# A change to a kernel

A Trainium2 kernel in Tile for eight cores. Each change is traced through the code before it is run; then its result is given, and at the end why.

## The inputs

From the reference program:

~~~python
kernel_name = 'mk_flamingo_gated_d1_seqx_r4_59f3fa'
~~~

The reference program's inputs, by name, type and shape, before any split over the cores:

~~~text
x: bfloat16 [4, 512, 512]
ctx_512: bfloat16 [4, 512, 128]
g_xattn: bfloat16 [1]
g_ffn: bfloat16 [1]
L0_xattn_W_k: bfloat16 [128, 128]
L0_xattn_b_k: bfloat16 [128]
L0_xattn_ln_gamma: bfloat16 [512]
L0_xattn_ln_beta: bfloat16 [512]
L0_ffn_gate_w: bfloat16 [512, 32]
L0_ffn_e_bias: bfloat16 [32]
L0_ffn_Wu: bfloat16 [32, 512, 256]
L0_ffn_Wd: bfloat16 [32, 256, 512]
L0_ffn_Wsu: bfloat16 [512, 1024]
L0_ffn_Wsd: bfloat16 [1024, 512]
~~~

## The kernel

This version passes the check below.

~~~python
from contextlib import ExitStack
import concourse.bass as bass
import concourse.tile as tile
from concourse import mybir
from concourse.libnrt import PhysicalAddress, get_dma_mask_from_physical, logical_to_physical_core_id
BF = mybir.dt.bfloat16
F32 = mybir.dt.float32
I32 = mybir.dt.int32
ALU = mybir.AluOpType
ACT = mybir.ActivationFunctionType
AX = mybir.AxisListType
ENG = mybir.EngineType
NT = 2
NE = 32
ME = 16
C = 32
DEPTH = 4
CAP = 32
MORE = -(-128 // CAP) - 1
PIECES = [(0, 0, 256), (0, 256, 512), (1, 0, 256), (1, 256, 512)]
TURNS = 32
W0, W1, W2 = 6, 2, 10
ISQ = 512 ** -0.5
def input_shard_spec():
    return {
        "x": (("core_a", "core_b"), "hbm", None),
        "ctx_512": (("core_a", "core_b"), None, None),
        "L0_ffn_Wu": ("hbm", None, None),
        "L0_ffn_Wd": ("hbm", None, None),
    }
def kernel(tc, ins, outs):
    nc = tc.nc
    V, S, G, T = nc.vector, nc.scalar, nc.gpsimd, nc.tensor
    x, ctx = ins["x"], ins["ctx_512"]
    out = outs[0]
    with (
        tc.sbuf_pool(name="sb", bufs=1) as sb,
        tc.psum_pool(name="ps", bufs=1) as ps,
        ExitStack() as es,
    ):
        def pt_(tag, shape, dt=F32, bufs=1):
            return ps.tile(shape, dt, name="p_" + tag, tag=tag, bufs=bufs)
        def mm(shape, dt=F32):
            return pt_("mm", shape, dt, 3)
        def hb_(shape, dt=F32):
            return pt_("up", shape, dt, 1)
        rhb = sb.tile([128, NT, 512], BF, name="rhb")
        rpk = sb.tile([128, 2, NT, ME], BF, name="rpk")
        rpt = sb.tile([128, NT, 512], BF, name="rpt")
        every = [sb.tile([128, 8, b - a], BF, name="every%d" % k) for k, (t, a, b) in enumerate(PIECES)]
        cc = es.enter_context(tc.collective(replica_groups=[list(range(8))],
                                            shared_outs=[rhb[:], rpk[:], rpt[:]] + [e[:] for e in every],
                                            sems=4 + 2 * len(PIECES)))
        def to_partner(dst, src, sem):
            for arm in tc.SwitchCoreId([ENG.Pool], n=256):
                d = logical_to_physical_core_id(arm.logical ^ 1, arm.node_id_4)
                pa = PhysicalAddress.from_phys(d)
                s = src(arm.logical % 2) if callable(src) else src
                cc.remote_dma(dst, s, remote_sem=cc.sems[sem], pid=pa.pnc, routing_id=pa.rid,
                              dma_engine_mask=get_dma_mask_from_physical(arm.pa.phys, d))
        xs = sb.tile([128, NT, 512], BF, name="xs")
        wk = sb.tile([128, 128], BF, name="wk")
        cx = sb.tile([128, 4, 128], BF, name="cx")
        gam = sb.tile([128, 512], BF, name="gam")
        bet = sb.tile([128, 512], BF, name="bet")
        ebi = sb.tile([128, NE], BF, name="ebi")
        gx = sb.tile([128, 2], BF, name="gx")
        gate = sb.tile([128, 4, NE], BF, name="gate")
        wsu = sb.tile([128, 4, 1024], BF, name="wsu")
        wsd = sb.tile([128, 8, 512], BF, name="wsd")
        wu = sb.tile([128, ME, 4, 256], BF, name="wu")
        wd = sb.tile([128, ME, 2, 512], BF, name="wd")
        nc.sync.dma_start(out=cx[:], in_=ctx[0].rearrange("(p c) d -> p c d", c=4))
        nc.scalar.dma_start(out=wk[:], in_=ins["L0_xattn_W_k"][:, :])
        nc.sync.dma_start(out=xs[:], in_=x[0].rearrange("(p t) d -> p t d", t=NT))
        nc.sync.dma_start(out=gam[:], in_=ins["L0_xattn_ln_gamma"][:].partition_broadcast(128))
        nc.sync.dma_start(out=gate[:], in_=ins["L0_ffn_gate_w"].rearrange("(c p) e -> p c e", p=128))
        nc.sync.dma_start(out=gx[:, 0:1], in_=ins["g_xattn"][:].partition_broadcast(128))
        nc.sync.dma_start(out=bet[:], in_=ins["L0_xattn_ln_beta"][:].partition_broadcast(128))
        nc.sync.dma_start(out=gx[:, 1:2], in_=ins["g_ffn"][:].partition_broadcast(128))
        nc.sync.dma_start(out=ebi[:], in_=ins["L0_ffn_e_bias"][:].partition_broadcast(128))
        wq = []
        def wload(o, i):
            d = nc.sync.dma_start(out=o, in_=i)
            if len(wq) >= DEPTH:
                tc.add_manual_dep(d.ins, wq[-DEPTH].ins.name,
                                  mybir.DependencyInfo(mybir.DependencyClass.Sync, mybir.DependencyReason.SCHED_ONLY),
                                  reason="bounded queue")
            wq.append(d)
        def load_quad(q):
            for e in range(4 * q, 4 * q + 4):
                wload(wu[:, e], ins["L0_ffn_Wu"][e].rearrange("(c p) i -> p c i", p=128))
            for e in range(4 * q, 4 * q + 4):
                wload(wd[:, e], ins["L0_ffn_Wd"][e].rearrange("(c p) h -> p c h", p=128))
        for c in range(4):
            wload(wsu[:, c], ins["L0_ffn_Wsu"][c * 128:(c + 1) * 128])
        load_quad(0)
        for c in range(4):
            wload(wsd[:, 2 * c:2 * c + 2], ins["L0_ffn_Wsd"][c * 256:(c + 1) * 256].rearrange("(c p) e -> p c e", p=128))
        for q in range(1, ME // 4):
            load_quad(q)
        es.enter_context(tc.manual_schedule(engines={ENG.PE, ENG.Activation, ENG.DVE}))
        warm = sb.tile([128, 1], F32, name="warm")
        mh = sb.tile([128, 1], F32, name="mh")
        onb = sb.tile([128, 512], BF, name="onb")
        ones = sb.tile([128, 128], F32, name="ones")
        idf = sb.tile([128, 128], F32, name="idf")
        idb = sb.tile([128, 128], BF, name="idb")
        tri = sb.tile([128, 128], BF, name="tri")
        iot = sb.tile([128, C, ME], BF, name="iot")
        gsp = sb.tile([128, NT, 8], F32, name="gsp")
        g8 = sb.tile([128, NT, 8], F32, name="g8")
        t8 = sb.tile([128, NT, 8], F32, name="t8")
        V.memset(onb[:], 1.0)
        V.memset(warm[:], 0.0)
        V.memset(mh[:], -0.5)
        V.memset(ones[:], 1.0)
        V.memset(gsp[:], -1.0e30)
        half = V.partition_id() % 2
        own_e, own_h = bass.ds(half * ME, ME), bass.ds(half, 1)
        G.affine_select(out=idb[:], in_=onb[:, 0:128], pattern=[[-1, 128]], base=0, channel_multiplier=1,
                        compare_op=ALU.is_equal, fill=0.0)
        G.affine_select(out=idf[:], in_=ones[:], pattern=[[-1, 128]], base=0, channel_multiplier=1,
                        compare_op=ALU.is_equal, fill=0.0)
        G.affine_select(out=tri[:], in_=onb[:, 0:128], pattern=[[1, 128]], base=0, channel_multiplier=-1,
                        compare_op=ALU.is_gt, fill=0.0)
        G.iota(iot[:], pattern=[[1, C], [0, ME]], base=1, channel_multiplier=0, allow_small_or_imprecise_dtypes=True)
        S.activation(warm[:], warm[:], ACT.Exp)
        def keep_warm(n, tag):
            w = hb_([128, 256]) if tag == "up" else pt_(tag, [128, 256])
            for _ in range(n):
                T.matmul(w[:], onb[:, 0:128], onb[:, 0:256], start=True, stop=True)
        st1 = sb.tile([128, NT, 6], F32, name="st1")
        mv1 = sb.tile([128, NT, 2], F32, name="mv1")
        keep_warm(W0, "a3")
        ctp = mm([128, 4, 128], BF)
        for j in range(4):
            T.transpose(ctp[:, j], cx[:, j], idb[:])
        wkp = hb_([128, 128], BF)
        T.transpose(wkp[:], wk[:], idb[:])
        cxT = sb.tile([128, 512], BF, name="cxT")
        cxc = sb.tile([128, 512], BF, name="cxc")
        csum = sb.tile([128, 1], F32, name="csum")
        cmean = sb.tile([128, 1], F32, name="cmean")
        wkT = sb.tile([128, 128], BF, name="wkT")
        xT = sb.tile([128, 4, NT, 128], BF, name="xT")
        kvcT = sb.tile([128, 512], BF, name="kvcT")
        kv = sb.tile([128, 4, 128], BF, name="kv")
        kvg = sb.tile([128, 512], BF, name="kvg")
        nbet = sb.tile([128, 512], BF, name="nbet")
        oT = sb.tile([128, NT, 128], BF, name="oT")
        sq = sb.tile([128, 512], BF, name="sq")
        S.activation(cxT[:].rearrange("d (p c) -> d c p", c=4), ctp[:], ACT.Copy, accum_out=csum[:])
        V.tensor_copy(wkT[:], wkp[:])
        V.tensor_scalar(cmean[:], csum[:], 1.0 / 512, None, ALU.mult)
        V.tensor_scalar(cxc[:], cxT[:], cmean[:], None, ALU.subtract)
        keep_warm(W1, "a3")
        xtp = [pt_("a%d" % t, [128, 4, 128], BF) for t in range(NT)]
        def x_transposes(t):
            for c in range(4):
                T.transpose(xtp[t][:, c], xs[:, t, c * 128:(c + 1) * 128], idb[:])
        x_transposes(0)
        x_transposes(1)
        kvp = mm([128, 4, 128])
        kvTp = [mm([128, 512]), hb_([128, 512])]
        for j in range(4):
            T.matmul(kvp[:, j], cxc[:, j * 128:(j + 1) * 128], wkT[:], start=True, stop=True)
        for k in range(2):
            T.matmul(kvTp[k][:], wkT[:], cxc[:], start=True, stop=True)
        V.bn_stats(st1[:, 0], xs[:, 0])
        S.copy(xT[:, :, 0], xtp[0][:])
        V.tensor_copy(xT[:, :, 1], xtp[1][:])
        S.copy(kv[:], kvp[:])
        V.scalar_tensor_tensor(kvg[:], kvTp[0][:], -1.0, gam[:], ALU.mult, ALU.mult)
        S.copy(kvcT[:], kvTp[1][:])
        V.bn_stats(st1[:, 1], xs[:, 1])
        gmh = sb.tile([128, NE], F32, name="gmh")
        gtc = sb.tile([128, 4, NE], F32, name="gtc")
        ghl = sb.tile([128, 2, 4, NE], BF, name="ghl")
        lgx = sb.tile([128, NT, NE], F32, name="lgx")
        lg = sb.tile([128, NT, NE], F32, name="lg")
        tg = sb.tile([128, 2], F32, name="tg")
        ep2 = sb.tile([128, NT], F32, name="ep2")
        m3 = sb.tile([128, NT], F32, name="m3")
        nm3 = sb.tile([128, NT], F32, name="nm3")
        eb5 = sb.tile([128, NE], F32, name="eb5")
        op = [mm([128, 128]), pt_("a3", [128, 128])]
        gmp = mm([128, NE])
        scp = [pt_("a%d" % (2 * t), [128, 512]) for t in range(NT)]
        for t in range(NT):
            for c in range(4):
                T.matmul(op[t][:], kv[:, c], xT[:, c, t], start=c == 0, stop=c == 3)
            S.copy(oT[:, t], op[t][:])
        T.matmul(scp[0][:], oT[:, 0], kvcT[:], start=True, stop=True)
        for c in range(4):
            T.matmul(gmp[:], onb[:, 0:128], gate[:, c], start=c == 0, stop=c == 3)
        T.matmul(scp[1][:], oT[:, 1], kvcT[:], start=True, stop=True)
        for t in range(NT):
            V.bn_aggr(mv1[:, t], st1[:, t])
        V.tensor_scalar(ep2[:], mv1[:, :, 1], 5.12e-4, 5.12e-9, ALU.mult, ALU.add)
        x1 = sb.tile([128, NT, 512], F32, name="x1")
        va2 = sb.tile([128, NT], F32, name="va2")
        r2 = sb.tile([128, NT], F32, name="r2")
        va3 = sb.tile([128, NT], F32, name="va3")
        r3 = sb.tile([128, NT], F32, name="r3")
        nmx = sb.tile([128, NT], F32, name="nmx")
        sm = sb.tile([128, NT], F32, name="sm")
        cf = sb.tile([128, NT], F32, name="cf")
        hb = sb.tile([128, NT, 512], BF, name="hb")
        hT = sb.tile([128, 4, NT, 128], BF, name="hT")
        z = [sb.tile([128, 512], F32, name="z", bufs=2) for t in range(NT)]
        nz = [sb.tile([128, 512], F32, name="nz", bufs=2) for t in range(NT)]
        ex = [sb.tile([128, 512], F32, name="ex", bufs=2) for t in range(NT)]
        x1T = [sb.tile([128, 4, 128], F32, name="x1T", bufs=2) for t in range(NT)]
        sg = [pt_("a%d" % (2 * t + 1), [128, 512]) for t in range(NT)]
        for t in range(NT):
            o = slice(t, t + 1)
            S.activation(sq[:], scp[t][:], ACT.Square, scale=ISQ, accum_out=va2[:, o])
            G.tensor_tensor(va2[:, o], va2[:, o], ep2[:, o], ALU.add)
            G.tensor_tensor(r2[:, o], va2[:, o], mh[:], ALU.pow)
        for t in range(NT):
            T.matmul(sg[t][:], oT[:, t], kvg[:], start=True, stop=True)
        S.activation(tg[:], gx[:], ACT.Tanh)
        V.tensor_scalar(gmh[:], gmp[:], 1.0 / 1024, None, ALU.mult)
        V.tensor_scalar(nbet[:], bet[:], -1.0, None, ALU.mult)
        V.scalar_tensor_tensor(gtc[:], gate[:], 0.5, gmh[:].unsqueeze(1).to_broadcast([128, 4, NE]),
                               ALU.mult, ALU.subtract)
        V.tensor_scalar(eb5[:], ebi[:], 0.5, None, ALU.add)
        V.tensor_copy(ghl[:, 0], gtc[:])
        V.scalar_tensor_tensor(m3[:], tg[:, 0:1].to_broadcast([128, NT]), 1.0 / 512, mv1[:, :, 0], ALU.mult, ALU.add)
        V.tensor_tensor(ghl[:, 1], gtc[:], ghl[:, 0], ALU.subtract)
        V.tensor_scalar(nm3[:], m3[:], -ISQ, None, ALU.mult)
        lgxp = mm([128, NT, NE])
        for t in range(NT):
            for k in range(2):
                for c in range(4):
                    T.matmul(lgxp[:, t], xT[:, c, t], ghl[:, k, c], start=(k, c) == (0, 0), stop=(k, c) == (1, 3))
        keep_warm(W2, "up")
        for t in range(NT):
            o = slice(t, t + 1)
            S.mul(z[t][:], sg[t][:], r2[:, o])
            V.tensor_tensor_reduce(nz[t][:], z[t][:], nbet[:], 1.0, 3.0e38, ALU.add, ALU.min, nmx[:, o])
        V.tensor_copy(lgx[:], lgxp[:])
        for t in range(NT):
            o = slice(t, t + 1)
            S.activation(ex[t][:], nz[t][:], ACT.Exp, scale=-1.0, bias=nmx[:, o], accum_out=sm[:, o])
            V.reciprocal(cf[:, o], sm[:, o])
            V.tensor_tensor(cf[:, o], cf[:, o], tg[:, 0:1], ALU.mult)
            V.scalar_tensor_tensor(x1[:, t], ex[t][:], cf[:, o], xs[:, t], ALU.mult, ALU.add)
        lgp = [mm([128, 4, NE]) for t in range(NT)]
        xp = []
        st3 = sb.tile([128, 6], F32, name="st3")
        mv3 = sb.tile([128, 2], F32, name="mv3")
        th = sb.tile([128, NT, NE], F32, name="th")
        for t in range(NT):
            xp.append(pt_("a%d" % t, [128, 4, 128]))
            for c in range(4):
                T.transpose(xp[t][:, c], ex[t][:, c * 128:(c + 1) * 128], idf[:])
            S.copy(x1T[t][:], xp[t][:])
            if t == 0:
                S.activation(sq[:], x1[:, 0], ACT.Square, scale=ISQ, bias=nm3[:, 0:1], accum_out=va3[:, 0:1])
        V.bn_stats(st3[:], x1[:, 1])
        G.tensor_scalar(va3[:, 0:1], va3[:, 0:1], 1e-5, None, ALU.add)
        G.tensor_tensor(r3[:, 0:1], va3[:, 0:1], mh[:], ALU.pow)
        hp = [hb_([128, 4, 128], BF), pt_("a0", [128, 4, 128], BF)]
        sf = sb.tile([128, NT, NE], F32, name="sf")
        m8 = sb.tile([128, NT, 4, 8], F32, name="m8")
        def logits(t, c):
            T.matmul(lgp[t][:], x1T[t][:, c], gtc[:, c].unsqueeze(1).to_broadcast([128, 4, NE]),
                     start=c == 0, stop=c == 3)
        def h_norm(t):
            V.tensor_scalar(hb[:, t], x1[:, t], m3[:, t:t + 1], r3[:, t:t + 1], ALU.subtract, ALU.mult)
        def h_transposes(t):
            for c in range(4):
                T.transpose(hp[t][:, c], hb[:, t, c * 128:(c + 1) * 128], idb[:])
            S.copy(hT[:, :, t], hp[t][:])
        def logits_end(t):
            V.scalar_tensor_tensor(lg[:, t], lgp[t][:, 0], cf[:, t:t + 1], lgx[:, t], ALU.mult, ALU.add)
        def tanh(t):
            S.activation(th[:, t], lg[:, t], ACT.Tanh, scale=r3[:, t:t + 1])
        def group_max(t):
            V.scalar_tensor_tensor(sf[:, t], th[:, t], 0.5, eb5[:], ALU.mult, ALU.add)
            for g in range(4):
                V.max(m8[:, t, g], sf[:, t, 8 * g:8 * g + 8])
        for c in range(4):
            logits(0, c)
        for c in range(3):
            logits(1, c)
        h_norm(0)
        h_transposes(0)
        logits(1, 3)
        V.bn_aggr(mv3[:], st3[:])
        G.tensor_scalar(va3[:, 1:2], mv3[:, 1:2], 1e-5, None, ALU.add)
        G.tensor_tensor(r3[:, 1:2], va3[:, 1:2], mh[:], ALU.pow)
        logits_end(0)
        tanh(0)
        group_max(0)
        logits_end(1)
        tanh(1)
        h_norm(1)
        group_max(1)
        to_partner(rhb[:], hb[:], 0)
        sa = sb.tile([128, 8, NT * 128], BF, name="sa")
        sus = {}
        def shared_up(s2, t, k):
            if s2 not in sus:
                sus[s2] = pt_("a%d" % (2, 3, 1, 2)[s2], [128, 2, NT * 128])
            up, si = sus[s2], s2 * 2 + k
            for c in range(4):
                T.matmul(up[:, k, t * 128:(t + 1) * 128], wsu[:, c, si * 128:(si + 1) * 128], hT[:, c, t],
                         start=c == 0, stop=c == 3)
            if (t, k) == (1, 1):
                sr = sb.tile([128, 2, NT * 128], BF, name="sr", bufs=3)
                S.activation(sr[:], up[:], ACT.Relu)
                if s2 in (0, 3):
                    S.activation(sa[:, 2 * s2:2 * s2 + 2], sr[:], ACT.Square)
                else:
                    G.tensor_tensor(sa[:, 2 * s2:2 * s2 + 2], sr[:], sr[:], ALU.mult)
        shared_up(0, 0, 0)
        shared_up(0, 0, 1)
        h_transposes(1)
        for s2, t, k in [(1, 0, 0), (1, 0, 1), (2, 0, 0), (2, 0, 1), (0, 1, 0), (0, 1, 1), (1, 1, 0), (1, 1, 1), (2, 1, 0)]:
            shared_up(s2, t, k)
        sc = sb.tile([128, NT, NE], F32, name="sc")
        V.tensor_tensor(gsp[:, :, 0:4], m8[:, :, :, 0], m8[:, :, :, 1], ALU.add)
        V.tensor_scalar(sc[:], th[:], 0.5, 0.5, ALU.mult, ALU.add)
        gr = sb.tile([128, NT, 8], F32, name="gr")
        for t in range(NT):
            V.max(g8[:, t], gsp[:, t])
        V.memset(g8[:, :, 2:8], 3.0e38)
        for t in range(NT):
            V.match_replace(gr[:, t], g8[:, t], gsp[:, t], -2.0e30)
        gm = sb.tile([128, NT, 8], F32, name="gm")
        V.tensor_tensor(gm[:], gr[:], gsp[:], ALU.not_equal)
        ma = sb.tile([128, NT, NE], F32, name="ma")
        V.tensor_tensor(ma[:].rearrange("p t (g k) -> p t g k", g=4), sf[:].rearrange("p t (g k) -> p t g k", g=4),
                        gm[:, :, 0:4].unsqueeze(3).to_broadcast([128, NT, 4, 8]), ALU.mult)
        for t in range(NT):
            V.max(t8[:, t], ma[:, t])
        V.memset(t8[:, :, 4:8], 3.0e38)
        mr = sb.tile([128, NT, NE], F32, name="mr")
        for t in range(NT):
            V.match_replace(mr[:, t], t8[:, t], ma[:, t], -2.0e30)
        sel = sb.tile([128, NT, NE], BF, name="sel")
        V.tensor_tensor(sel[:], mr[:], ma[:], ALU.not_equal)
        pop = mm([128, NT, NE])
        T.matmul(pop[:].rearrange("p t e -> p (t e)"), tri[:], sel[:].rearrange("p t e -> p (t e)"), start=True, stop=True)
        shared_up(2, 1, 1)
        pk = sb.tile([128, 2, 2, NT, ME], BF, name="pk")
        mine = sb.tile([128, 2, NT, ME], BF, name="mine")
        P = sb.tile([128, 2, NT, C, ME], BF, name="P")
        Pw = sb.tile([128, 2, NT, ME, C], BF, name="Pw")
        PT = sb.tile([128, 2, NT, 4, 128], BF, name="PT")
        src_h, src_p = [hb, rhb], [mine, rpk]
        def build_P(sd, t, a=0, b=ME):
            V.tensor_tensor(P[:, sd, t, :, a:b], src_p[sd][:, 0, t, a:b].unsqueeze(1).to_broadcast([128, C, b - a]),
                            iot[:, :, a:b], ALU.is_equal)
        def build_Pw(sd, t):
            (G if sd else V).tensor_tensor(Pw[:, sd, t].rearrange("p e s -> p s e"), P[:, sd, t],
                            src_p[sd][:, 1, t].unsqueeze(1).to_broadcast([128, C, ME]), ALU.mult)
        ws = sb.tile([128, NT, NE], F32, name="ws")
        dn = sb.tile([128, NT], F32, name="dn")
        rc = sb.tile([128, NT], F32, name="rc")
        for t in range(NT):
            V.scalar_tensor_tensor(ws[:, t], sc[:, t], 2.5, sel[:, t], ALU.mult, ALU.mult, accum_out=dn[:, t:t + 1])
        V.scalar_tensor_tensor(mine[:, 0], pop[:, :, own_e], 1.0, sel[:, :, own_e], ALU.add, ALU.mult)
        V.tensor_scalar(dn[:], dn[:], 0.4, 1e-20, ALU.mult, ALU.add)
        build_P(0, 0, 0, 4)
        build_P(0, 1, 0, 4)
        build_P(0, 0, 4, ME)
        build_P(0, 1, 4, ME)
        V.reciprocal(rc[:], dn[:])
        for t in range(NT):
            V.scalar_tensor_tensor(pk[:, :, 0, t], pop[:, t].rearrange("p (f e) -> p f e", f=2), 1.0,
                                   sel[:, t].rearrange("p (f e) -> p f e", f=2), ALU.add, ALU.mult)
        acc = [[pt_("a%d" % (2 * sd + t), [128, 512]) for t in range(NT)] for sd in range(2)]
        def build_PT(sd):
            ptp = mm([128, NT, 4, 128], BF)
            for t in range(NT):
                for q in range(4):
                    T.transpose(ptp[:, t, q], Pw[:, sd, t, 4 * q:4 * q + 4].rearrange("p e s -> p (e s)"), idb[:])
            S.copy(PT[:, sd, 0], ptp[:, 0])
            V.tensor_copy(PT[:, sd, 1], ptp[:, 1])
        order = [(0, 0), (0, 1), (1, 0), (1, 1), (1, 2), (1, 3), (0, 2), (0, 3)]
        xgs, ups, ars, ats, yss = {}, {}, {}, {}, {}
        def gather(i):
            sd, q = order[i]
            xg = sb.tile([128, 4, 4, NT, C], BF, name="xg", bufs=2)
            for c2 in range(2):
                gp = mm([128, 2, 4, NT, C])
                for k in range(2):
                    c = 2 * c2 + k
                    for t in range(NT):
                        T.matmul(gp[:, k, :, t], src_h[sd][:, t, c * 128:(c + 1) * 128],
                                 P[:, sd, t, :, 4 * q:4 * q + 4].rearrange("p s e -> p e s"), start=True, stop=True)
                if c2:
                    S.copy(xg[:, 2 * c2:2 * c2 + 2], gp[:])
                else:
                    V.tensor_copy(xg[:, 2 * c2:2 * c2 + 2], gp[:])
            xgs[i] = xg
        def up_(i, split=False, between=None):
            sd, q = order[i]
            xg = xgs[i]
            aR = sb.tile([128, 4, 2, NT, C], BF, name="aR", bufs=2)
            aT = sb.tile([128, 4, 2, NT, C], BF, name="aT", bufs=2)
            ats[i], ars[i] = aT, aR
            for n, js in enumerate([(0, 2), (2, 4)] if split else [(0, 4)]):
                up = (mm if split and n == 0 else hb_)([128, js[1] - js[0], 2, NT * C])
                for j in range(*js):
                    for ic in range(2):
                        for c in range(4):
                            T.matmul(up[:, j - js[0], ic], wu[:, 4 * q + j, c, ic * 128:(ic + 1) * 128],
                                     xg[:, c, j].rearrange("p t s -> p (t s)"), start=c == 0, stop=c == 3)
                S.activation(aR[:, js[0]:js[1]].rearrange("p e i t s -> p (e i t s)"),
                             up[:].rearrange("p e i k -> p (e i k)"), ACT.Relu)
                if split:
                    square(i, js)
                    if n == 0:
                        between()
        def square(i, js=(0, 4)):
            w = slice(*js)
            V.tensor_tensor(ats[i][:, w], ars[i][:, w], ars[i][:, w], ALU.mult)
        def down(i, t, eng=None):
            sd, q = order[i]
            av = ats[i]
            yp = mm([128, 512])
            for ic in range(2):
                for j in range(4):
                    T.matmul(yp[32 * j:32 * j + 32], av[:, j, ic, t], wd[:, 4 * q + j, ic],
                             start=ic == 0, stop=ic == 1, tile_position=(0, 32 * j), skip_group_check=True)
            ys = sb.tile([128, 512], BF, name="ys", bufs=4)
            if (eng or (V, S)[t]) is S:
                S.copy(ys[:], yp[:])
            else:
                V.tensor_copy(ys[:], yp[:])
            yss[i, t] = ys
        def combine(i, t, w=slice(0, 512), last=False):
            sd, q = order[i]
            T.matmul(acc[sd][t][:, w], PT[:, sd, t, q], yss[i, t][:, w], start=q == 0 and (sd, t) != (0, 0),
                     stop=last or sd == 1 and q == 3, skip_group_check=True)
        def shared_down(t, w, a, b):
            for si in range(a, b):
                T.matmul(acc[0][t][:, w], sa[:, si, t * 128:(t + 1) * 128], wsd[:, si, w], start=(t, si) == (0, 0), stop=False,
                         skip_group_check=True)
        po = sb.tile([128, 2, NT, MORE * ME], BF, name="po")
        pw = sb.tile([128, 2, NT, MORE * ME], BF, name="pw")
        Po = sb.tile([128, 2 * NT, C, 4], BF, name="Po")
        Pwo = sb.tile([128, 2 * NT, 4, C], BF, name="Pwo")
        PTo = sb.tile([128, 2 * NT, 128], BF, name="PTo")
        xgo = sb.tile([128, 4, 4, 2 * NT, C], BF, name="xgo")
        aRo = sb.tile([128, 2, 4, 2 * NT, C], BF, name="aRo", tag="nz", bufs=2)
        aTo = sb.tile([128, 2, 4, 2 * NT, C], BF, name="aTo", tag="nz", bufs=2)
        yso = sb.tile([128, 512], BF, name="yso")
        wuo = wsu[:].rearrange("p c (e i) -> p c e i", e=4)
        wdo = sb.tile([128, 4, 2, 512], BF, name="wdo")
        turn = tc.alloc_semaphore("turn")
        def overflow(longest):
            pb = mm([128, 2 * NT, 128], BF)
            b0, b1 = mm([128, 512]), mm([128, 512])
            tiles = [(sd, t) for sd in range(2) for t in range(NT)]
            state = [0, 0]
            def go(eng, *steps):
                eng.wait_ge(turn, state[0] + state[1])
                for f in steps:
                    last = f()
                last.then_inc(turn, 1)
                state[1] += 1
            def pe(*a, **k):
                return lambda: T.matmul(*a, skip_group_check=True, **k)
            with tc.tile_critical(name="overflow", sync_engine=ENG.PE):
                for sd in range(2):
                    for r in range(MORE):
                        go(V, lambda: V.tensor_scalar(po[:, sd, :, ME * r:ME * r + ME], src_p[sd][:, 0],
                                                      float(CAP * (r + 1)), None, ALU.subtract),
                           lambda: V.tensor_copy(pw[:, sd, :, ME * r:ME * r + ME], src_p[sd][:, 1]))
                base = state[1]
                with nc.Fori(0, ((longest - 1) // CAP) * 4, engines=[ENG.PE, ENG.Activation, ENG.DVE]) as o:
                    state[:] = [o * TURNS + base, 0]
                    for sd in range(2):
                        bc = [a[:, sd, :, bass.ds(o * 4, 4)].unsqueeze(2).to_broadcast([128, NT, C, 4]) for a in (po, pw)]
                        w = slice(2 * sd, 2 * sd + 2)
                        go(V, lambda: V.tensor_tensor(Po[:, w], bc[0],
                                                      iot[:, :, 0:4].unsqueeze(1).to_broadcast([128, NT, C, 4]), ALU.is_equal))
                        go(V, lambda: V.tensor_tensor(Pwo[:, w].rearrange("p a e s -> p a s e"), Po[:, w], bc[1], ALU.mult))
                    go(V, lambda: V.tensor_copy(wuo, wu[:, bass.ds((o % 4) * 4, 4)]),
                       lambda: V.tensor_copy(wdo[:], wd[:, bass.ds((o % 4) * 4, 4)]))
                    go(T, *[lambda a=a: T.transpose(pb[:, a], Pwo[:, a].rearrange("p e s -> p (e s)"), idb[:])
                            for a in range(4)])
                    go(S, lambda: S.copy(PTo[:], pb[:]))
                    for c in range(4):
                        gp = b0[:].rearrange("p (e a s) -> p e a s", e=4, a=4)
                        go(T, *[pe(gp[:, :, a], src_h[sd][:, t, c * 128:(c + 1) * 128],
                                   Po[:, a].rearrange("p s e -> p e s"), start=True, stop=True)
                                for a, (sd, t) in enumerate(tiles)])
                        go(V, lambda: V.tensor_copy(xgo[:, c], gp))
                    for ic in range(2):
                        go(T, *[pe(b1[:, 128 * j:128 * j + 128], wuo[:, j, c, ic * 128:(ic + 1) * 128],
                                   xgo[:, c, j].rearrange("p a s -> p (a s)"), start=c == 0, stop=c == 3)
                                for j in range(4) for c in range(4)])
                        go(S, lambda: S.activation(aRo[:, ic].rearrange("p e a s -> p (e a s)"), b1[:], ACT.Relu))
                    go(V, lambda: V.tensor_tensor(aTo[:], aRo[:], aRo[:], ALU.mult))
                    for a, (sd, t) in enumerate(tiles):
                        go(T, *[pe(b0[32 * j:32 * j + 32], aTo[:, ic, j, a], wdo[:, j, ic],
                                   start=ic == 0, stop=ic == 1, tile_position=(0, 32 * j))
                                for ic in range(2) for j in range(4)])
                        go(S, lambda: S.copy(yso[:], b0[:]))
                        go(T, pe(acc[sd][t][:], PTo[:, a], yso[:], start=False, stop=False))
                    assert state[1] == TURNS
        full = slice(0, 512)
        shared_down(0, full, 0, 2)
        gather(0)
        for t in range(NT):
            V.tensor_scalar(pk[:, :, 1, t], ws[:, t].rearrange("p (f e) -> p f e", f=2), rc[:, t:t + 1], None, ALU.mult)
        V.tensor_copy(mine[:, 1].unsqueeze(1), pk[:, own_h, 1])
        to_partner(rpk[:], lambda h: pk[:, 1 - h], 1)
        cc.wait_inc(cc.sems[0], 16, acquire=[rhb[:]])
        cc.wait_inc(cc.sems[1], 16, acquire=[rpk[:]])
        build_Pw(0, 0)
        build_Pw(0, 1)
        for t in range(NT):
            for k in range(2):
                shared_up(3, t, k)
        shared_down(0, full, 2, 4)
        up_(0)
        gather(1)
        square(0)
        build_PT(0)
        fl = sb.tile([128, 2, NT * ME], BF, name="fl")
        cnt = sb.tile([1, 1], I32, name="cnt")
        for t in range(NT):
            build_P(1, t, 0, 4)
        for t in range(NT):
            build_P(1, t, 4, ME)
        for sd in range(2):
            V.tensor_scalar(fl[:, sd], src_p[sd][:, 0].rearrange("p t e -> p (t e)"), 0.5, None, ALU.is_gt)
        for t in range(NT):
            build_Pw(1, t)
        shared_down(0, full, 4, 6)
        up_(1)
        gather(2)
        square(1)
        shared_down(0, full, 6, 8)
        for i in range(2):
            for t in range(NT):
                down(i, t)
        for i in (2, 4):
            up_(i)
            gather(i + 1)
            square(i)
            for j in (i - 2, i - 1):
                for t in range(NT):
                    combine(j, t)
            if i == 2:
                build_PT(1)
            up_(i + 1)
            gather(i + 2)
            square(i + 1)
            for j in (i, i + 1):
                for t in range(NT):
                    down(j, t)
            if i == 2:
                flp = mm([1, 2 * NT * ME])
                T.matmul(flp[:], onb[:, 0:1], fl[:].rearrange("p a b -> p (a b)"), start=True, stop=True)
                V.tensor_reduce(cnt[:], flp[:], AX.X, ALU.max)
        longest = nc.values_load(cnt[:], engines=[ENG.PE, ENG.Activation, ENG.DVE], min_val=0, max_val=128,
                                 skip_runtime_bounds_check_because="a count of the tokens of one tile")
        with tc.If(longest > CAP):
            overflow(longest)
        px = [sb.tile([128, 512], BF, name="px%d" % t) for t in range(NT)]
        xr = [sb.tile([128, 512], F32, name="xr%d" % t, tag="z", bufs=2) for t in range(NT)]
        ob = [sb.tile([128, b - a], BF, name="ob%d" % k) for k, (t, a, b) in enumerate(PIECES)]
        def exchange(t):
            V.tensor_scalar(px[t][:], acc[1][t][:], tg[:, 1:2], None, ALU.mult)
            to_partner(rpt[:, t], px[t][:], 2 + t)
            cc.wait_inc(cc.sems[2 + t], 16, acquire=[rpt[:, t]])
            for t_, a, b in PIECES:
                if t_ == t:
                    G.tensor_tensor(xr[t][:, a:b], rpt[:, t, a:b], x1[:, t, a:b], ALU.add)
        def finish(k, src):
            t, a, b = PIECES[k]
            V.scalar_tensor_tensor(ob[k][:], src, tg[:, 1:2], xr[t][:, a:b], ALU.mult, ALU.add)
        combine(4, 0)
        combine(5, 0)
        exchange(0)
        gather(7)
        V.scalar_tensor_tensor(x1[:, 1], acc[0][1][:], tg[:, 1:2], x1[:, 1], ALU.mult, ALU.add)
        up_(6)
        square(6)
        up_(7, True, lambda: combine(4, 1))
        combine(5, 1)
        exchange(1)
        down(6, 0, S)
        down(7, 0, S)
        last = [pt_("a%d" % (2 + n), [128, 256]) for n in range(2)]
        def second(n, si):
            for k in si:
                T.matmul(last[n][:], sa[:, k, 128:256], wsd[:, k, 256 * n:256 * n + 256], start=k == 0, stop=False)
        def second_combine(n):
            for i in (6, 7):
                T.matmul(last[n][:], PT[:, 0, 1, order[i][1]], yss[i, 1][:, 256 * n:256 * n + 256],
                         start=False, stop=i == 7)
        second(0, range(0, 4))
        combine(6, 0)
        combine(7, 0, full, True)
        finish(0, acc[0][0][:, 0:256])
        finish(1, acc[0][0][:, 256:512])
        down(6, 1, S)
        down(7, 1, S)
        second(0, range(4, 8))
        second(1, range(0, 3))
        second_combine(0)
        finish(2, last[0][:])
        second(1, range(3, 8))
        second_combine(1)
        finish(3, last[1][:])
        of = out[:, :, :].rearrange("b i d -> (b i) d").rearrange("(r p t) d -> r t p d", t=NT, p=128)
        for arm in tc.SwitchCoreId([ENG.Pool, ENG.SP], n=256):
            r = arm.logical % 8
            if r:
                dst = logical_to_physical_core_id(arm.logical - r, arm.node_id_4)
                pa = PhysicalAddress.from_phys(dst)
                mask = get_dma_mask_from_physical(arm.pa.phys, dst)
                for k in range(len(PIECES)):
                    cc.remote_dma(every[k][:, r], ob[k][:], remote_sem=cc.sems[4 + 2 * k + r // 4], pid=pa.pnc,
                                  routing_id=pa.rid, dma_engine_mask=mask)
            else:
                cc.wait_entry_barrier(synchronizes=[e[:] for e in every])
                inc = [0, 0]
                for q in range(1, 8):
                    inc[q // 4] += bin(get_dma_mask_from_physical(
                        logical_to_physical_core_id(arm.logical + q, arm.node_id_4), arm.pa.phys)).count("1")
                for k, (t, a, b) in enumerate(PIECES):
                    if k == 0:
                        for j in range(2):
                            nc.sync.dma_start(out=of[0, 0, :, PIECES[j][1]:PIECES[j][2]], in_=ob[j][:])
                    elif k > 1:
                        nc.sync.dma_start(out=of[0, t, :, a:b], in_=ob[k][:])
                    for g, (lo, hi) in enumerate([(1, 4), (4, 8)]):
                        cc.wait_inc(cc.sems[4 + 2 * k + g], inc[g], acquire=[every[k][:, lo:hi]])
                        nc.sync.dma_start(out=of[lo:hi, t, :, a:b].rearrange("r p d -> p r d"), in_=every[k][:, lo:hi])
~~~

## The check

Each version is built for the chip and then run in the instruction-level simulator with its race detector on. The run must end, and the outputs must be finite and agree with the reference within bounds. A version can fail by a data race, a semaphore race, a deadlock, NaN or inf, wrong values, a read of memory that it has not written, or a refusal by the build. The simulator fills memory that was never written with NaN and refuses most reads of bytes that still belong to an earlier tile. Tile gives a tile its slot at its first write; tiles of one tag take their slots in the order in which the code first writes them, while other ready work may be reordered; a deadlock over slots is found when the kernel is built.

## Change 1, to the kernel above

~~~diff
--- before.py
+++ after.py
@@ -278,27 +278,28 @@
             V.scalar_tensor_tensor(lg[:, t], lgp[t][:, 0], cf[:, t:t + 1], lgx[:, t], ALU.mult, ALU.add)
         def tanh(t):
             S.activation(th[:, t], lg[:, t], ACT.Tanh, scale=r3[:, t:t + 1])
-        def group_max(t):
+        def sf_(t):
             V.scalar_tensor_tensor(sf[:, t], th[:, t], 0.5, eb5[:], ALU.mult, ALU.add)
-            for g in range(4):
-                V.max(m8[:, t, g], sf[:, t, 8 * g:8 * g + 8])
         for c in range(4):
             logits(0, c)
         for c in range(3):
             logits(1, c)
         h_norm(0)
-        h_transposes(0)
-        logits(1, 3)
         V.bn_aggr(mv3[:], st3[:])
         G.tensor_scalar(va3[:, 1:2], mv3[:, 1:2], 1e-5, None, ALU.add)
         G.tensor_tensor(r3[:, 1:2], va3[:, 1:2], mh[:], ALU.pow)
         logits_end(0)
         tanh(0)
-        group_max(0)
+        h_transposes(0)
+        logits(1, 3)
+        sf_(0)
         logits_end(1)
         tanh(1)
         h_norm(1)
-        group_max(1)
+        sf_(1)
+        for t in range(NT):
+            for g in range(4):
+                V.max(m8[:, t, g], sf[:, t, 8 * g:8 * g + 8])
         to_partner(rhb[:], hb[:], 0)
         sa = sb.tile([128, 8, NT * 128], BF, name="sa")
         sus = {}
~~~

### Trace

1. The diff has one hunk in three parts.
 - `group_max(t)` becomes `sf_(t)`, which keeps only the write of `sf[:, t]` and loses the four `V.max` into `m8[:, t, g]`.
 - `h_transposes(0)` (reads `hb[:, 0]`, writes `hp[0]`, tag "up", then `hT[:, :, 0]`) and `logits(1, 3)` (last matmul into `lgp[1]`, tag "mm") move behind `logits_end(0)` and `tanh(0)`.
 - `sf_(0)` and `sf_(1)` stand where the `group_max` calls stood, and the eight `V.max` form one loop before `to_partner(rhb[:], hb[:], 0)`. No shape, semaphore or tag changes.

2. Names first. `group_max` has two callers in the printed kernel, and both are replaced. `sf_` is defined before its first call and collides with no name; the tile is `sf`. `NT`, `m8` and `sf` all exist by then. The loop variables `t` and `g` are plain Python names; later loops rebind them, and the helpers take `t` as an argument.

3. PE order. Before: logits(0,0..3), logits(1,0..2), four transposes of `hb[:, 0]`, logits(1,3). After: the moved calls put only DVE, Pool and ACT work ahead of them, so the PE stream is the same list. `lgp[1]` keeps start at c=0 and stop at c=3. The transposes in between go to `hp[0]` in the "up" bank. The Trainium skill's PSUM page says a transpose of 2-byte elements clears the written-bits of its own bank. Does that hit the open group? "up" and "mm" tiles hold different banks, so `lgp[1]` keeps its bits.

4. ACT order. Before: ..., copy of `hT` 0, tanh(0), tanh(1). After: tanh(0), copy of `hT` 0, tanh(1). Could the fixed order close a cycle? tanh(0) needs `lg[:, 0]` from `logits_end(0)` and `r3[:, 0:1]` from Pool. `logits_end(0)` needs `lgp[0]` (closed by PE before any transpose), `cf` and `lgx`, and on DVE it follows h_norm(0) and bn_aggr. Those two need `x1`, `m3`, `r3` column 0 and `st3`, all produced earlier. Nothing on that path needs the `hT` copy, so ACT reaches the copy.

5. DVE order after: h_norm(0), bn_aggr, logits_end(0), sf(0), logits_end(1), h_norm(1), sf(1), then max for t=0 g=0..3 and t=1 g=0..3. sf(0) waits for tanh(0), which waits for logits_end(0) ahead of it: forward only. logits_end(1) waits for logits(1,3), which on PE waits for the transposes, which wait for h_norm(0), the first in this list. h_norm(1) waits for Pool's `r3[:, 1:2]`, which needs bn_aggr, also earlier. tanh(1) waits for logits_end(1) and the `hT` copy; the copy waits for the transposes and, in ACT's order, for tanh(0). sf(1) waits for tanh(1). No edge points backward.

6. PSUM slots. `hp[0]` needs the single "up" slot, last held by the W2 `keep_warm` tile, whose writers are earlier on PE. `hp[1]` on "a0" follows `xp[0]`, read by the ACT copy into `x1T[0]`, far earlier. The three "mm" slots hold `lgxp`, `lgp[0]` and `lgp[1]`; the next "mm" first write is `pop`, after both logits ends. First-write order per tag is unchanged, and the last uses of these old holders stay ahead of the new first writes, so no slot deadlock follows.

7. Does `m8` get all its data before use? t in {0,1}, g in {0..3} writes `m8[:, t, g]` of 8 values from `sf[:, t, 8g:8g+8]`; last trip t=1, g=3 reads columns 24..31. That covers what `gsp[:, :, 0:4]` reads from `m8[:, :, :, 0]` and `[..., 1]`. `sf[:, 0]` has no writer between sf(0) and the max trips, so values are identical. The skill's VectorE page warns that a same-engine read after write needs a semaphore; these tiles are tracked by Tile, and the code is outside any critical section, so the dependency from sf(1) to max(1,0) is generated.

8. Pool and the exchange. `to_partner` reads `hb[:]`, written by h_norm(0) and h_norm(1), both still before it. The eight max operations touch neither `hb` nor `rhb`. The send count on semaphore 0 and its wait of 16 are unchanged. Pool's `va3`/`r3` operations keep their order.

9. Readers of the moved `hT[:, :, 0]`: the first is shared_up(0, 0, 0), traced after the copy. `th` is read again by `sc` later, unmodified.

10. The riskiest new access is the ACT queue running tanh(0) ahead of the `hT` copy; step 4's line, `lgp[0]` closed before any transpose, settles it. The arithmetic is the same and only waiting time shifts. The forecast is a pass.

Verdict before the run: it passes the check (chance of passing: 97 in 100).

### Result

The version passed the check.

## Why change 1 passed

A near version read memory that it had not written, or went out of bounds:

~~~text
concourse.bass_interp.WorkerFailure: Worker process crashed during simulation: 1 (exit code 1), 2 (exit code 1), 3 (exit code 1), 4 (exit code 1), 5 (exit code 1), 6 (exit code 1), 7 (exit code 1), 8 (exit code 1)
Worker 1 raised RuntimeError: Attempt to read data for sbuf tensor lg_261 (id: 54) accessed memory that's uninitialized
(The other workers' errors are in this exception's `raised`, and on stderr.)
~~~

From that version to this one:

~~~diff
--- before.py
+++ after.py
@@ -286,14 +286,14 @@
             logits(1, c)
         h_norm(0)
-        tanh(0)
-        h_transposes(0)
-        tanh(1)
-        logits(1, 3)
         V.bn_aggr(mv3[:], st3[:])
         G.tensor_scalar(va3[:, 1:2], mv3[:, 1:2], 1e-5, None, ALU.add)
         G.tensor_tensor(r3[:, 1:2], va3[:, 1:2], mh[:], ALU.pow)
         logits_end(0)
+        tanh(0)
+        h_transposes(0)
+        logits(1, 3)
         sf_(0)
         logits_end(1)
+        tanh(1)
         h_norm(1)
         sf_(1)
~~~

The risk lies in where `tanh(t)` stands relative to `logits_end(t)`. `tanh(t)` reads `lg[:, t]`, and the only writer of that slice is the `V.scalar_tensor_tensor(lg[:, t], ...)` in `logits_end(t)`. Tile derives a dependency from the order in which the code writes the accesses, so a read written ahead of its only writer gets no edge from it.

In this version `logits_end(0)` precedes `tanh(0)` and `logits_end(1)` precedes `tanh(1)`, so each activation waits for its own column.

The near version issued `tanh(0)` and `tanh(1)` before both ends. Its message names `lg_261` as uninitialized, which fits the ScalarE read of `lg` there. Which of the two calls tripped is not printed; `tanh(0)`, the first, is likely. The same early `tanh(1)` would also have read `r3[:, 1:2]` before the `G.tensor_tensor` that writes it.

The other moves are harmless. The PE list is unchanged, since only DVE, Pool and ACT work was crossed. On ACT, `tanh(0)` now precedes the copy into `hT[:, :, 0]`, and its inputs do not depend on that copy. The eight `V.max` now follow both writes of `sf` (before the change, the four of t=0 came ahead of the write of `sf[:, 1]`) and still precede the read of `m8` for `gsp`. The rule comes from the Tile notes on tracking by access history, and from the message.

On a chip. No chip run of this version is shown, and a pass in the simulator leaves that open.

The trace in hindsight. The forecast was right. Steps 4 and 5 decided it: `logits_end(t)` stands before `tanh(t)` for both columns, and no edge on ACT or DVE points backward. Step 7 closed the coverage of `m8`. Step 3 argued that separate banks keep the open `lgp[1]` group intact; the PE order there is the same as in the passing kernel, so that doubt was never opened by the change. The run settles the slot order of step 6 for the build. Step 10 named the ACT reordering as the riskiest access, while the near version shows that the write of `lg` before its read is the line that matters; step 4 had traced that same path.

To carry over. When calls to small helpers are reordered in a Tile kernel, list for each moved call the slices it reads and check that the helper writing each slice is still called earlier in the code, because a read written before its only writer gets no dependency on it.
